# A change to a kernel

A Trainium2 kernel in Tile for eight cores. Each change is traced through the code before it is run; then its result is given, and at the end why.

## The inputs

From the reference program:

~~~python
kernel_name = 'mk_prb_d1_jaxref_r4_4adf6a'
~~~

The reference program's inputs, by name, type and shape, before any split over the cores:

~~~text
L0_attn_x: bfloat16 [1, 2048, 512]
L0_attn_x_q: bfloat16 [1, 1, 512]
L0_attn_x_k: bfloat16 [1, 1, 512]
L0_attn_x_v: bfloat16 [1, 1, 512]
L0_attn_Wq: bfloat16 [512, 512]
L0_attn_Wk: bfloat16 [512, 512]
L0_attn_Wv: bfloat16 [512, 512]
L0_attn_emb0: bfloat16 [1, 1, 512]
L0_attn_emb1: bfloat16 [1, 1, 512]
L0_ffn_Wr: bfloat16 [64, 512]
L0_ffn_router_bias: bfloat16 [64]
L0_ffn_affinity: bfloat16 [64, 4]
L0_ffn_te_W1: bfloat16 [256, 512]
L0_ffn_te_b1: bfloat16 [256]
L0_ffn_te_W2: bfloat16 [4, 256]
L0_ffn_te_b2: bfloat16 [4]
L0_ffn_Wg: bfloat16 [64, 512, 128]
L0_ffn_Wu: bfloat16 [64, 512, 128]
L0_ffn_Wd: bfloat16 [64, 128, 512]
L0_ffn_Sg: bfloat16 [2, 512, 512]
L0_ffn_Su: bfloat16 [2, 512, 512]
L0_ffn_Sd: bfloat16 [2, 512, 512]
~~~

## The kernel

This version passes the check below. Parts that the changes do not touch are left out, as marked.

~~~python
import numpy as np
import ml_dtypes
import concourse.bass as bass
from concourse import mybir
from concourse.kernels.custom_comms.mesh import (
    tile_mesh_allgather_device,
    tile_mesh_alltoall_device,
)
BF = mybir.dt.bfloat16
F32 = mybir.dt.float32
I32 = mybir.dt.int32
U32 = mybir.dt.uint32
ALU = mybir.AluOpType
ACTF = mybir.ActivationFunctionType
AX = mybir.AxisListType
ALL = [list(range(8))]
NT = 18
CAP = 288
NX = NT - 8
T = 2048
TH = 0.001
def input_shard_spec():
    return {"L0_attn_x": (None, ("core_a", "core_b", "hbm"), None)}
def kernel(tc, ins, outs):
# ... lines 25 to 30 left out
    rows = lambda a: np.tile(np.asarray(a, dtype=np.float64)[None, :], (128, 1))
# ... lines 32 to 44 left out
    def build(parts, dt):
        off, o = {}, 0
        for n, a in parts:
            off[n] = (o, a.shape[1])
            o += a.shape[1]
        return off, np.concatenate([a for _, a in parts], 1).astype(dt)
# ... lines 51 to 56 left out
    xn_own_d = nc.dram_tensor("xn_own_d", [256, 512], BF)
    ret_d = nc.dram_tensor("ret_d", [8 * CAP, 512], BF)
    xn_all_d = ret_d[0:T, :]
    rcv_d = nc.dram_tensor("rcv_d", [8 * CAP + 128, 512], BF)
    from contextlib import ExitStack
    with ExitStack() as st:
        cst = st.enter_context(tc.tile_pool(name="cst", bufs=1))
        wk = st.enter_context(tc.tile_pool(name="wk", bufs=2))
        ps = st.enter_context(tc.tile_pool(name="ps", bufs=1, space=bass.MemoryType.PSUM))
        def ps1(tag, shape, dt=F32):
            return ps.tile(list(shape), dt, tag=tag, bufs=2 if tag in "Sg" else 1, name="ps" + tag)
        def psS(shape=(128, 512), dt=F32):
            return ps1("S", shape, dt)
        turn = [0]
        def psR(shape=(128, 512), dt=F32):
            turn[0] += 1
            return ps1("Sg"[turn[0] % 2], shape, dt)
        ET = mybir.EngineType
        with tc.manual_schedule():
            def after(dma, ev):
                tc.add_manual_dep(getattr(dma, "ins", dma), getattr(ev, "ins", ev).name, mybir.DependencyInfo(mybir.DependencyClass.Sync, mybir.DependencyReason.DATA), reason="keep the DMA rings short")
            cbt = cst.tile(list(cb.shape), BF, name="cbt")
            cft = cst.tile(list(cf.shape), F32, name="cft")
            B = lambda n: cbt[:, offb[n][0]:offb[n][0] + offb[n][1]]
            C = lambda n: cft[:, offf[n][0]:offf[n][0] + offf[n][1]]
            xo = cst.tile([128, 2, 512], BF, name="xo")
            Wr_n = cst.tile([64, 512], BF, name="Wr_n")
            te1_n = cst.tile([128, 2, 512], BF, name="te1_n")
            te2_n = cst.tile([4, 256], BF, name="te2_n")
            aff = cst.tile([128, 64, 4], BF, name="aff")
            b1 = cst.tile([128, 2], BF, name="b1")
            b2 = cst.tile([128, 4], BF, name="b2")
            rb = cst.tile([128, 64], BF, name="rb")
            bef = cst.tile([1, 1024], BF, name="bef")
            ownm = cst.tile([128, 16], F32, name="ownm")
            mix = cst.tile([128, 3, 4], BF, name="mix")
            wn = {c: cst.tile([128, 4, 512], BF, name="wn" + c) for c in "qkv"}
            def load_wn(c):
                return nc.sync.dma_start(out=wn[c][:], in_=ins["L0_attn_W" + c][:, :].rearrange("(o p) d -> p o d", p=128))
            nc.sync.dma_start(out=xo[:], in_=x[0].rearrange("(i p) d -> p i d", p=128))
            nc.scalar.dma_start(out=cbt[:], in_=cb_d[:, :])
            nc.sync.dma_start(out=Wr_n[:], in_=ins["L0_ffn_Wr"][:, :])
            nc.scalar.dma_start(out=te1_n[:], in_=ins["L0_ffn_te_W1"][:, :].rearrange("(o p) d -> p o d", p=128))
            nc.sync.dma_start(out=te2_n[:], in_=ins["L0_ffn_te_W2"][:, :])
            nc.scalar.dma_start(out=cft[:], in_=cf_d[:, :])
# ... lines 102 to 107 left out
            kbt = cst.tile([65, T], BF, name="kbt")
            va = cst.tile([128, 16, 65], BF, name="va")
            zero = cst.tile([128, 512], BF, name="zero")
            nc.gpsimd.memset(zero[:], 0.0)
            nc.gpsimd.memset(kbt[64:65, :], 1.0)
            nc.gpsimd.memset(va[:, :, 64:65], 1.0)
            identb = B("ident")
            bs = cst.tile([128, 2, 6], F32, name="bs")
            mv = cst.tile([128, 2, 2], F32, name="mv")
            for i in range(2):
                nc.vector.bn_stats(bs[:, i, :], xo[:, i, :])
            for i in range(2):
                nc.vector.bn_aggr(mv[:, i, :], bs[:, i, :])
            rs = cst.tile([128, 2], F32, name="rs")
            ve = cst.tile([128, 2], F32, name="ve")
            nc.vector.tensor_scalar(ve[:], mv[:, :, 1], 1e-5, None, op0=ALU.add)
            mh = cst.tile([128, 2], F32, name="mh")
            nc.gpsimd.memset(mh[:], -0.5)
            nc.gpsimd.tensor_tensor(rs[:], ve[:], mh[:], op=ALU.pow)
            xn = cst.tile([128, 2, 512], BF, name="xn")
            for i in range(2):
                nc.vector.tensor_scalar(xn[:, i, :], xo[:, i, :], mv[:, i, 0:1], rs[:, i:i + 1], op0=ALU.subtract, op1=ALU.mult)
            xT = cst.tile([128, 4, 256], BF, name="xT")
            pt = ps1("t", [128, 4, 256], BF)
            for k in range(4):
                for i in range(2):
                    nc.tensor.transpose(pt[:, k, i * 128:(i + 1) * 128], xo[:, i, k * 128:(k + 1) * 128], identb)
            nc.scalar.copy(xT[:], pt[:])
            pw = ps1("o", [128, 4, 64], BF)
            for k in range(4):
                nc.tensor.transpose(pw[:, k, :], Wr_n[:, k * 128:(k + 1) * 128], identb[0:64, 0:64])
            WrT = cst.tile([128, 4, 64], BF, name="WrT")
            nc.vector.tensor_copy(WrT[:], pw[:])
            te1T = cst.tile([128, 4, 256], BF, name="te1T")
# ... lines 142 to 149 left out
            te2T = cst.tile([128, 2, 4], F32, name="te2T")
# ... lines 151 to 154 left out
                    nc.tensor.matmul(pm[:, k:k + 1], xn[:, i, k * 128:(k + 1) * 128], B("ones")[:, 0:1], start=(i == 0), stop=(i == 1))
            for k in range(4):
                nc.tensor.matmul(pm[:, 4 + k:5 + k], xn[:, 1, k * 128:(k + 1) * 128], identb[:, 127:128], start=True, stop=True)
            xms = cst.tile([128, 8], F32, name="xms")
            ev_xms = nc.vector.tensor_copy(xms[:], pm[:])
            xma = cst.tile([128, 8, 8], F32, name="xma")
# ... lines 161 to 166 left out
            emb = cst.tile([128, 2, 512], BF, name="emb")
            embh = cst.tile([128, 2, 64], BF, name="embh")
# ... lines 169 to 173 left out
            WgS = cst.tile([128, 2, 8, 4, 128], BF, name="WgS")
            WdS = cst.tile([128, 8, 512], BF, name="WdS")
            Sgu = cst.tile([128, 2, 2, 4, 512], BF, name="Sgu", tag="big0")
            Sg, Su = Sgu[:, 0], Sgu[:, 1]
            Sd = cst.tile([128, 2, 4, 512], BF, name="Sd")
            def load_w(w, h):
                nmn = ("Wg", "Wu")[w]
                return nc.sync.dma_start(out=WgS[:, w, h * 4:h * 4 + 4].rearrange("p e k f -> p e (k f)"), in_=ins["L0_ffn_" + nmn][bass.ds(pid * 8 + h * 4, 4), :, :].rearrange("e (p k) f -> p e (k f)", k=4))
            def load_d(h):
                return nc.sync.dma_start(out=WdS[:, h * 4:h * 4 + 4], in_=ins["L0_ffn_Wd"][bass.ds(pid * 8 + h * 4, 4), :, :].rearrange("e f d -> f e d"))
            def load_s(tl, nmn, i):
                return nc.sync.dma_start(out=tl[:, i], in_=ins["L0_ffn_" + nmn][i].rearrange("(k p) d -> p k d", p=128))
            tile_mesh_allgather_device(tc, xn_all_d, xn_own_d[:, :], replica_groups=ALL)
            xnT = cst.tile([128, 4, 257], BF, name="xnT")
# ... lines 188 to 192 left out
            mixf = cst.tile([128, 3, 4], F32, name="mixf")
            nc.vector.tensor_copy(mixf[:], mix[:])
            D = cst.tile([128, 4, 256], BF, name="D")
            inT = cst.tile([128, 3, 4, 256], BF, name="inT")
            def mixin(ci):
                for k in range(4):
                    nc.scalar.activation(inT[:, ci, k, :], D[:, k, :], ACTF.Copy, scale=mixf[:, ci, k:k + 1])
            def mixadd(ci):
                nc.vector.tensor_add(inT[:, ci, :, :], inT[:, ci, :, :], xnT[:, :, 1:257])
            wT = {c: cst.tile([128, 4, 512], BF, name=f"wT{c}") for c in "qkv"}
            def wtrans(c):
                for h in range(2):
                    ptw = psR((128, 2, 512), BF)
                    for k in range(2):
                        for o in range(4):
                            nc.tensor.transpose(ptw[:, k, o * 128:(o + 1) * 128], wn[c][:, o, (2 * h + k) * 128:(2 * h + k + 1) * 128], identb)
                    nc.scalar.copy(wT[c][:, 2 * h:2 * h + 2, :], ptw[:])
            pr = ps1("o", [128, 3, 64])
            for k in range(4):
                nc.tensor.matmul(pr[:, 2, :], B("ones"), WrT[:, k, :], start=(k == 0), stop=(k == 3))
# ... lines 213 to 215 left out
            cs = cst.tile([128, 64], F32, name="cs")
            nc.vector.tensor_copy(cs[:], pr[:, 2, :])
            Lraw = cst.tile([128, 2, 64], F32, name="Lraw")
            nm = cst.tile([128, 2], F32, name="nm")
            nc.vector.tensor_scalar(nm[:], mv[:, :, 0], -1.0, None, op0=ALU.mult)
            for i in range(2):
                tmp = wk.tile([128, 64], F32, name="tmpl")
                nc.vector.scalar_tensor_tensor(tmp[:], cs[:], nm[:, i:i + 1], pr[:, i, :], op0=ALU.mult, op1=ALU.add)
                nc.vector.tensor_scalar(Lraw[:, i, :], tmp[:], rs[:, i:i + 1], None, op0=ALU.mult)
            LBr = cst.tile([128, 2, 64], F32, name="LBr")
# ... lines 226 to 228 left out
            xmT = cst.tile([128, 4], F32, name="xmT")
            nc.vector.tensor_reduce(out=xmT[:], in_=xma[:, :, 0:4].rearrange("p r k -> p k r"), axis=AX.X, op=ALU.add)
            xmh = cst.tile([128, 2, 4], BF, name="xmh")
            nc.vector.tensor_copy(xmh[:, 0, :], xmT[:])
            nc.vector.tensor_sub(xmh[:, 1, :], xmT[:], xmh[:, 0, :])
            prv = cst.tile([128, 4, 8], F32, name="prv")
            nc.vector.tensor_tensor(prv[:], xma[:, :, 4:8].rearrange("p r k -> p k r"), ownm[:, 8:16].unsqueeze(1).to_broadcast([128, 4, 8]), op=ALU.mult)
            with nc.allow_low_precision("one nonzero term"):
                nc.vector.tensor_reduce(out=xnT[:, :, 0], in_=prv[:], axis=AX.X, op=ALU.add)
            nc.vector.tensor_sub(D[:], xnT[:, :, 0:256], xnT[:, :, 1:257])
            ph = ps1("t", [128, 2])
# ... lines 240 to 243 left out
            h1 = cst.tile([128, 2, 128], F32, name="h1")
            for o in range(2):
                nc.scalar.activation(h1[:, o, :], ph[:, o:o + 1].to_broadcast([128, 128]), ACTF.Gelu, bias=b1[:, o:o + 1], scale=1.0 / T)
            pz = ps1("t", [128, 4])
            for o in range(2):
                nc.tensor.matmul(pz[:], h1[:, o, :], te2T[:, o, :], start=(o == 0), stop=(o == 1))
            mixin(0)
            z = cst.tile([128, 4], F32, name="z")
            ev_z = nc.vector.tensor_add(z[:], pz[:], b2[:])
            zm = cst.tile([128, 4], F32, name="zm")
            nc.vector.tensor_reduce(out=zm[:, 0:1], in_=z[:], axis=AX.X, op=ALU.max, negate=True)
            nc.scalar.activation(z[:], z[:], ACTF.Exp, bias=zm[:, 0:1], accum_out=zm[:, 1:2])
            mixadd(0)
            wtrans("k")
            mixin(1)
            nc.vector.reciprocal(zm[:, 2:3], zm[:, 1:2])
            nc.vector.tensor_scalar(z[:], z[:], zm[:, 2:3], 0.5, op0=ALU.mult, op1=ALU.mult)
            dom = cst.tile([128, 64], F32, name="dom")
            nc.vector.tensor_scalar(dom[:], aff[:, :, 0], z[:, 0:1], None, op0=ALU.mult)
            for n in range(1, 4):
                nc.vector.scalar_tensor_tensor(dom[:], aff[:, :, n], z[:, n:n + 1], dom[:], op0=ALU.mult, op1=ALU.add)
            after(load_wn("v"), ev_z)
            qks = cst.tile([128, 8, 256], BF, name="qks")
            qks4 = qks[:].rearrange("p (m two) t -> p two m t", two=2)
            def qk(ci, c):
                for h in range(2):
                    pq = psR((128, 2, 256))
                    for m in range(2):
                        for k in range(4):
                            nc.tensor.matmul(pq[:, m, :], wT[c][:, k, (2 * h + m) * 128:(2 * h + m + 1) * 128], inT[:, ci, k, :], start=(k == 0), stop=(k == 3))
                    for two in range(2):
                        nc.scalar.copy(qks4[ci * 64:(ci + 1) * 64, two, 2 * h:2 * h + 2], pq[two * 64:(two + 1) * 64])
            qk(0, "q")
            LB = cst.tile([128, 2, 64], F32, name="LB")
            nc.vector.tensor_tensor(LB[:], LBr[:], bc2(dom[:]), op=ALU.add)
            v8 = cst.tile([128, 2, 8], F32, name="v8")
            rep = cst.tile([128, 2, 64], F32, name="rep")
            for i in range(2):
                nc.vector.max(v8[:, i, :], LB[:, i, :])
            nc.vector.memset(v8[:, :, 4:8], 3.0e38)
            for i in range(2):
                nc.vector.match_replace(out=rep[:, i, :], in_to_replace=v8[:, i, :], in_values=LB[:, i, :], imm_value=-3.0e38)
            M = cst.tile([128, 2, 64], BF, name="M")
            nc.vector.tensor_tensor(M[:], LB[:], rep[:], op=ALU.is_gt)
            pk = ps1("y", [128, 3, 64])
            for i in range(2):
                nc.tensor.matmul(pk[:, 0, :], B("ones"), M[:, i, :], start=(i == 0), stop=(i == 1))
            cown = cst.tile([1, 64], BF, name="cown")
            nc.vector.tensor_copy(cown[:], pk[0:1, 0, :])
            cnt = cst.tile([1, 8, 64], BF, name="cnt")
            tile_mesh_allgather_device(tc, cnt[:], cown[:], "R p e -> S p R e", replica_groups=ALL)
            nc.tensor.matmul(pk[:, 1, :], B("ustr"), M[:, 0, :], start=True, stop=True)
            nc.tensor.matmul(pk[:, 2, :], B("ones"), M[:, 0, :], start=True, stop=False)
            nc.tensor.matmul(pk[:, 2, :], B("ustr"), M[:, 1, :], start=False, stop=True)
            pb = ps1("t", [128, 2, 64])
            inc = cst.tile([128, 2, 64], BF, name="inc")
            Mf = M[:].rearrange("p i e -> p (i e)")
            incf = inc[:].rearrange("p i e -> p (i e)")
            nc.vector.tensor_tensor_scan(incf, B("rm64"), Mf, 0.0, op0=ALU.mult, op1=ALU.add)
            rk = cst.tile([128, 3, 64], F32, name="rk")
            nc.vector.tensor_copy(rk[:], pk[:])
            nc.vector.tensor_mul(incf, incf, Mf)
            mixadd(1)
            qk(1, "k")
            mixin(2)
            wtrans("v")
            A = cst.tile([128, 8, 256], BF, name="A", tag="te1T")
            tile_mesh_alltoall_device(tc, A[:], qks[:], "R p S t -> S p R t", replica_groups=ALL)
            loc = cst.tile([128, 64], F32, name="loc")
            nc.vector.tensor_tensor_scan(loc[:], B("rm8"), rk[:, 0, :], 0.0, op0=ALU.mult, op1=ALU.add)
            nc.vector.tensor_sub(loc[:], loc[:], rk[:, 0, :])
            Qp = cst.tile([128, 2, 64], F32, name="Qp")
            nc.vector.tensor_tensor(Qp[:], rk[:, 1:3, :], bc2(loc[:]), op=ALU.add)
            nc.vector.tensor_scalar(Qp[:], Qp[:], 511.0, -256.0, op0=ALU.min, op1=ALU.add)
            def pick(dst, src):
                for i in range(2):
                    for j in range(4):
                        junk = wk.tile([128, 64], F32, name="junk", bufs=4)
                        nc.vector.scalar_tensor_tensor(junk[:], inc[:, i, :], float(j + 1), src[:, i, :], op0=ALU.is_equal, op1=ALU.mult, accum_out=dst[:, i * 4 + j:i * 4 + j + 1])
            w8 = lambda n, dt=F32: cst.tile([128, 8], dt, name=n)
            embm = cst.tile([128, 512], F32, name="embm", tag="te1_n")
            base = cst.tile([128, 2, 512], F32, name="base", tag="wTv")
            mixadd(2)
            for w in range(2):
                for r in range(8):
                    nc.tensor.matmul(pb[:, w, :], B("ones")[0:1, :] if w else bef[:, r * 128:(r + 1) * 128], cnt[:, r, :], start=(r == 0), stop=(r == 7))
            nti = cst.tile([128, 2, 64], I32, name="nti")
            ev_cnt = nc.vector.tensor_scalar(nti[:, 0, :], pb[:, 1, :], 127.0, None, op0=ALU.add)
            after(load_s(Sg, "Sg", 0), ev_cnt)
            nc.vector.tensor_scalar(nti[:, 1, :], nti[:, 0, :], 7, None, op0=ALU.arith_shift_right)
            ntx = cst.tile([128, 64], F32, name="ntx")
            nc.vector.tensor_scalar(ntx[:], nti[:, 1, :], -1.0, 0.0, op0=ALU.add, op1=ALU.max)
            gr = cst.tile([128, 2, 64], F32, name="gr")
            nc.vector.tensor_tensor(gr[:], rk[:, 1:3, :], bc2(pb[:, 0, :]), op=ALU.add)
            Xi = cst.tile([128, 64], F32, name="Xi")
            nc.vector.tensor_tensor_scan(Xi[:], B("rm8"), ntx[:], 0.0, op0=ALU.mult, op1=ALU.add)
            dd = cst.tile([128, 64], F32, name="dd")
# ... lines 341 to 343 left out
            tt = cst.tile([128, 2, 64], F32, name="tt")
# ... lines 345 to 347 left out
            nc.vector.scalar_tensor_tensor(tt[:], Qp[:], 65536.0, tt[:], op0=ALU.mult, op1=ALU.add)
            load_s(Su, "Su", 0)
            pj = w8("pj")
            pick(pj, tt)
            pji = cst.tile([128, 5, 8], I32, name="pji")
# ... lines 353 to 357 left out
            hl = cst.tile([128, 4, 8], F32, name="hl")
# ... lines 359 to 361 left out
            nc.vector.tensor_scalar(ovq[:], hl[:, 2, :], CAP - 256.0, 1.0e6, op0=ALU.is_ge, op1=ALU.mult)
            nc.vector.tensor_scalar(v1[:], hl[:, 2, :], 0.0, -2.0, op0=ALU.is_ge, op1=ALU.mult)
            nc.vector.tensor_add(hl[:, 0, :], hl[:, 0, :], ovq[:])
            nc.vector.scalar_tensor_tensor(v1[:], v1[:], 1.0, C("tl1"), op0=ALU.add, op1=ALU.mult)
            hb = cst.tile([128, 4, 8], BF, name="hb")
            nc.vector.tensor_copy(hb[:, 1, :], hl[:, 1, :])
            nc.vector.tensor_copy(hb[:, 2, :], v1[:])
            nc.vector.tensor_copy(hb[:, 3, :], v2)
            vs = cst.tile([128, 2, 512], BF, name="vs", tag="xT")
            for i in range(2):
                pv_ = psR()
                for k in range(4):
                    nc.tensor.matmul(pv_[:], inT[:, 2, k, i * 128:(i + 1) * 128], wT["v"][:, k, :], start=(k == 0), stop=(k == 3))
                nc.scalar.activation(vs[:, i, :], pv_[:], ACTF.Tanh, scale=0.5)
            tile_mesh_alltoall_device(tc, va[:].rearrange("p (r i) f -> p r i f", i=2)[:, :, :, 0:64], vs[:], "R p i (S f) -> S p R i f", replica_groups=ALL)
            shg = cst.tile([128, 8, 256], BF, name="shg", tag="wTk")
            shu = cst.tile([128, 8, 2, 256], BF, name="shu")
            def shared_in(m):
                pg = psR((128, 2, 256))
                for w, tl in ((0, Sg), (1, Su)):
                    for k in range(4):
                        nc.tensor.matmul(pg[:, w, :], tl[:, m // 4, k, (m % 4) * 128:(m % 4 + 1) * 128], xnT[:, k, 1:257], start=(k == 0), stop=(k == 3))
                nc.scalar.activation(shg[:, m, :], pg[:, 0, :], ACTF.Tanh, scale=0.5)
                nc.scalar.copy(shu[:, m], pg[:])
            for m in range(4):
                shared_in(m)
            load_s(Sg, "Sg", 1)
            after(load_s(Su, "Su", 1), ev_hl)
            load_w(0, 0)
            oh0 = cst.tile([128, 8, 128], BF, name="oh0", tag="D")
            oh = cst.tile([128, 2, 8, 128], BF, name="oh", tag="wnv")
            hoh = cst.tile([128, 8, 8 * NT], BF, name="hoh", tag="bef")
            ptb = ps1("o", [128, 2, 8 * NT])
            b8 = lambda ap, n: ap.unsqueeze(2).to_broadcast([128, 8, n])
            nc.vector.tensor_tensor(oh0[:], B("iota128").unsqueeze(1).to_broadcast([128, 8, 128]), b8(hb[:, 1, :], 128), op=ALU.is_equal)
            nc.vector.tensor_tensor(oh[:, 0], oh0[:], b8(hb[:, 2, :], 128), op=ALU.mult)
            nc.vector.tensor_tensor(oh[:, 1], oh0[:], b8(hb[:, 3, :], 128), op=ALU.mult)
            for c in range(8):
                (nc.gpsimd if c % 2 else nc.vector).tensor_scalar(hoh[:, c, :], C("iotahi"), hl[:, 0, c:c + 1], None, op0=ALU.is_equal)
            for w in range(2):
                for c in range(8):
                    nc.tensor.matmul(ptb[:, w, :], oh[:, w, c, :], hoh[:, c, :], start=(c == 0), stop=(c == 7))
            tb = cst.tile([128, 8, 2, NT], BF, name="tb")
            nc.vector.tensor_copy(tb[:].rearrange("p s w n -> p w s n"), ptb[:].rearrange("p w (s n) -> p w s n", s=8))
            rt = cst.tile([128, 8, 2, NT], BF, name="rt")
            tile_mesh_alltoall_device(tc, rt[:].rearrange("p r v n -> p r (v n)"), tb[:].rearrange("p s v n -> p s (v n)"), "R p S f -> S p R f", replica_groups=ALL)
            Af = A[:].rearrange("p r t -> p (r t)")
            hold = cst.tile([128, T], BF, name="hold", tag="wnq")
            up = cst.tile([128, T], BF, name="up", tag="wnk")
            nc.vector.tensor_scalar(hold[:], Af, -TH, -0.5, op0=ALU.is_ge, op1=ALU.add)
            nc.vector.tensor_scalar(up[:], Af, TH, -0.5, op0=ALU.is_gt, op1=ALU.add)
            for m in range(4, 8):
                shared_in(m)
            Xo = cst.tile([128, 8, 8], F32, name="Xo")
            nc.vector.tensor_tensor(Xo[:], Xi[:].rearrange("p (c e) -> p e c", c=8), ownm[:, 0:8].unsqueeze(1).to_broadcast([128, 8, 8]), op=ALU.mult)
            Xow = w8("Xow")
            nc.vector.tensor_reduce(out=Xow[:], in_=Xo[:], axis=AX.X, op=ALU.add)
            tec = cst.tile([128, NX, 8], F32, name="tec")
            nc.vector.tensor_tensor(tec[:], C("iotx").unsqueeze(2).to_broadcast([128, NX, 8]), Xow[:].unsqueeze(1).to_broadcast([128, NX, 8]), op=ALU.is_ge)
            tef = cst.tile([128, NX], F32, name="tef")
            nc.vector.tensor_reduce(out=tef[:], in_=tec[:], axis=AX.X, op=ALU.add)
            tei = cst.tile([128, NX], I32, name="tei")
            nc.vector.tensor_scalar(tei[:], tef[:], 7.0, None, op0=ALU.min)
            wn_ = lambda n, dt=F32: cst.tile([128, NT], dt, name=n)
            nz = cst.tile([128, 8, NT], F32, name="nz")
            ev_nz = nc.vector.scalar_tensor_tensor(nz[:], rt[:, :, 0, :], 0.0, C("src256").unsqueeze(2).to_broadcast([128, 8, NT]), op0=ALU.not_equal, op1=ALU.mult)
            so, s1, s2, ab = wn_("so"), wn_("s1"), wn_("s2"), wn_("ab")
            nc.vector.tensor_reduce(out=so[:], in_=nz[:].rearrange("p r n -> p n r"), axis=AX.X, op=ALU.add)
            nc.vector.tensor_reduce(out=s1[:], in_=rt[:, :, 0, :].rearrange("p r n -> p n r"), axis=AX.X, op=ALU.add)
            nc.vector.scalar_tensor_tensor(ab[:], s1[:], -1.0, s1[:], op0=ALU.mult, op1=ALU.max)
            nc.vector.tensor_scalar(ab[:], ab[:], -1.0, 0.0, op0=ALU.add, op1=ALU.max)
            gidx, sidx = wn_("gidx", I32), wn_("sidx", I32)
            ev_g = nc.vector.tensor_tensor(gidx[:], ab[:], so[:], op=ALU.add)
            nc.vector.tensor_reduce(out=s2[:], in_=rt[:, :, 1, :].rearrange("p r n -> p n r"), axis=AX.X, op=ALU.add)
            nc.vector.scalar_tensor_tensor(s2[:], so[:], CAP / 256.0, s2[:], op0=ALU.mult, op1=ALU.add)
            neg_ = wn_("neg_")
            nc.vector.tensor_scalar(neg_[:], s1[:], 0.0, 256.0, op0=ALU.is_lt, op1=ALU.mult)
            nc.vector.tensor_add(s2[:], s2[:], neg_[:])
            pad_ = wn_("pad_")
            nc.vector.tensor_scalar(pad_[:], s1[:], 0.0, 100000.0, op0=ALU.is_equal, op1=ALU.mult)
            nc.vector.tensor_add(sidx[:], s2[:], pad_[:])
            after(load_w(1, 0), ev_nz)
            load_d(0)
            xgs = []
            for s in range(NT):
                xg = cst.tile([128, 512], BF, name=f"xg{s}")
                ev = nc.gpsimd.indirect_dma_start(out=xg[:], out_offset=None, in_=ret_d[:, :], in_offset=bass.IndirectOffsetOnAxis(ap=gidx[:, s:s + 1], axis=0))
                xgs.append(xg)
                if s == 3:
                    after(load_w(0, 1), ev)
                if s == 5:
                    after(load_w(1, 1), ev)
                if s == 7:
                    after(load_d(1), ev)
                if s in (11, 15):
                    after(load_s(Sd, "Sd", s == 15), ev)
            nc.vector.tensor_tensor(embm[:], emb[:, 0, :], emb[:, 1, :], op=ALU.add)
            for i in range(2):
                nc.vector.scalar_tensor_tensor(base[:, i, :], embm[:], 0.5, xo[:, i, :], op0=ALU.mult, op1=ALU.add)
            bits = cst.tile([128, T], BF, name="bits", tag="inT")
            nc.vector.tensor_tensor_scan(bits[:], up[:], hold[:], -0.5, op0=ALU.max, op1=ALU.min)
            def ffn(s0):
                pair = (s0, s0 + 1)
                wgv, wdv = {}, {}
                for s in pair:
                    if s < 8:
                        wgv[s] = lambda w, k, s=s: WgS[:, w, s, k, :]
                        wdv[s] = WdS[:, s, :]
                    else:
                        ev = nc.tensor.value_load(tei[0:1, s - 8:s - 7], min_val=0, max_val=7)
                        wgv[s] = lambda w, k, ev=ev: WgS[:, w, bass.ds(ev, 1), k, :].rearrange("p a f -> p (a f)")
                        wdv[s] = WdS[:, bass.ds(ev, 1), :].rearrange("p a d -> p (a d)")
                ptx = ps1("t", [128, 2, 4, 128], BF)
                for b, s in enumerate(pair):
                    xgk = xgs[s][:].rearrange("s (p k) -> s k p", k=4)
                    for k in range(4):
                        nc.tensor.transpose(ptx[:, b, k, :], xgk[:, k, :], identb)
                xgT = wk.tile([128, 2, 4, 128], BF, name="xgT", bufs=2)
                nc.vector.tensor_copy(xgT[:, 0], ptx[:, 0])
                nc.scalar.copy(xgT[:, 1], ptx[:, 1])
                pg = ps1("g", [128, 2, 2, 128])
                for b, s in enumerate(pair):
                    for w in range(2):
                        for k in range(4):
                            nc.tensor.matmul(pg[:, w, b, :], wgv[s](w, k), xgT[:, b, k, :], start=(k == 0), stop=(k == 3))
                th = wk.tile([128, 2, 128], F32, name="the", bufs=3)
                nc.scalar.activation(th[:], pg[:, 0], ACTF.Tanh, scale=0.5)
                nc.vector.scalar_tensor_tensor(th[:], th[:], 1.0, pg[:, 0], op0=ALU.add, op1=ALU.mult)
                hT = wk.tile([128, 2, 128], BF, name="hT", bufs=3)
                nc.vector.tensor_tensor(hT[:], th[:], pg[:, 1], op=ALU.mult)
                py = ps1("y", [128, 2, 512])
                ye = wk.tile([128, 2, 512], BF, name="ye", bufs=3)
                for b, s in enumerate(pair):
                    nc.tensor.matmul(py[:, b, :], hT[:, b, :], wdv[s], start=True, stop=True)
                    (nc.scalar.copy if b else nc.vector.tensor_copy)(ye[:, b, :], py[:, b, :])
                for b, s in enumerate(pair):
                    ins_ = nc.gpsimd.indirect_dma_start(out=ret_d[:, :], out_offset=bass.IndirectOffsetOnAxis(ap=sidx[:, s:s + 1], axis=0), in_=ye[:, b, :], in_offset=None, bounds_check=8 * CAP - 1, oob_is_err=False)
                    ins_ = getattr(ins_, "ins", ins_)
                    if s:
                        tc.declare_no_dep(ins_, group="ret", reason="the slots of different tiles return to different rows")
                    tc.add_to_no_dep_group("ret", ins_)
            ffn(0)
            qb = bits[0:65]
            nc.vector.tensor_copy(kbt[0:64, :], bits[64:128, :])
            kb = kbt[:]
            nc.scalar.activation(bits[64:65, :], bits[64:65, :], ACTF.Copy, scale=0.0)
            hm = cst.tile([128, 2, 8], I32, name="hm")
            ovf = w8("ovf")
            nc.vector.tensor_scalar(hm[:, 0, :], pji[:, 1, :], 63, None, op0=ALU.bitwise_and)
            nc.vector.tensor_scalar(hm[:, 1, :], pji[:, 1, :], 6, None, op0=ALU.arith_shift_right)
            nc.vector.tensor_scalar(ovf[:], hm[:, 0, :], float(NT), None, op0=ALU.is_ge)
            nc.vector.tensor_tensor(ovf[:], ovf[:], ovq[:], op=ALU.max)
            nc.vector.tensor_scalar(ovf[:], ovf[:], 1.0, None, op0=ALU.min)
            am = cst.tile([128, 3], F32, name="am")
            nc.vector.tensor_reduce(out=am[:, 0:1], in_=ovf[:], axis=AX.X, op=ALU.max)
            nc.vector.tensor_reduce(out=am[:, 1:2], in_=bits[:], axis=AX.X, op=ALU.max, apply_absolute_value=True)
            nc.vector.tensor_scalar(am[:, 1:2], am[:, 1:2], 0.5, 1.0, op0=ALU.is_le, op1=ALU.subtract)
            bad = cst.tile([128, 1], BF, name="bad")
            nc.vector.tensor_tensor(bad[:], am[:, 0:1], am[:, 1:2], op=ALU.subtract)
            pbad = ps1("o", [1, 1])
            nc.tensor.matmul(pbad[:], bad[:], B("ones")[:, 0:1], start=True, stop=True)
            badi = cst.tile([1, 1], I32, name="badi")
            nc.vector.tensor_scalar(badi[:], pbad[:], 0.0, None, op0=ALU.is_gt)
            ffn(2)
            bv = nc.values_load(badi[0:1, 0:1], engines=[ET.PE, ET.Activation, ET.DVE, ET.SP, ET.Pool], min_val=0, max_val=1)
            with tc.If(bv > 0):
                mx = cst.tile([128, 16, 4], F32, name="mx")
                nc.vector.memset(mx[:], -3.0e38)
                fbt = cst.tile([128, 8192], BF, name="fbt", tag="big0")
                ml = fbt[:, 4096:4096 + 16 * 65].rearrange("p (a b) -> p a b", a=16)
                fw = fbt[:, 0:1024].rearrange("p (w k f) -> p w k f", w=2, k=4)
                fd = fbt[:, 1024:1536]
                fh = fbt[:, 1536:1792]
                nc.vector.memset(ml, 0.0)
                for tt_ in range(16):
                    for c in range(tt_ // 4 + 1):
                        w = min(512, (tt_ + 1) * 128 - c * 512)
                        diag = c == tt_ // 4
                        pS = psS()
                        nc.tensor.matmul(pS[:, 0:w], qb[0:64, tt_ * 128:(tt_ + 1) * 128], kb[0:64, c * 512:c * 512 + w], start=True, stop=not diag)
                        if diag:
                            nc.tensor.matmul(pS[:, w - 128:w], B("neg"), identb, start=False, stop=True)
                        nc.vector.tensor_reduce(out=mx[:, tt_, c:c + 1], in_=pS[:, 0:w], axis=AX.X, op=ALU.max)
                mx1 = cst.tile([128, 16], F32, name="mx1")
                nc.vector.tensor_reduce(out=mx1[:], in_=mx[:], axis=AX.X, op=ALU.max)
                nc.vector.tensor_scalar(ml[:, :, 64], mx1[:], -1.0, None, op0=ALU.mult)
                for tt_ in range(16):
                    pS = psS()
                    nc.tensor.matmul(pS[0:65, 0:128], ml[:, tt_, :], identb, start=True, stop=True)
                    nc.vector.tensor_copy(qb[64:65, tt_ * 128:(tt_ + 1) * 128], pS[64:65, 0:128])
                fL = cst.tile([128, 2, 64], F32, name="fL")
                fE = cst.tile([128, 2, 64], F32, name="fE")
                fn = cst.tile([128, 2, 4], F32, name="fn")
                fo = cst.tile([128, 2, 64], F32, name="fo")
                nc.vector.tensor_tensor(fL[:], Lraw[:], bc2(dom[:]), op=ALU.add)
                nc.vector.tensor_reduce(out=fn[:, :, 0], in_=fL[:], axis=AX.X, op=ALU.max, negate=True)
                for i in range(2):
                    nc.scalar.activation(fE[:, i, :], fL[:, i, :], ACTF.Exp, bias=fn[:, i, 0:1], accum_out=fn[:, i, 1:2])
                    nc.vector.scalar_tensor_tensor(fE[:, i, :], fE[:, i, :], 1.0, M[:, i, :], op0=ALU.mult, op1=ALU.mult, accum_out=fn[:, i, 2:3])
                nc.vector.scalar_tensor_tensor(fn[:, :, 3], fn[:, :, 1], 1e-8, fn[:, :, 2], op0=ALU.mult, op1=ALU.add)
# ... lines 562 to 569 left out
                ft = cst.tile([128, 256], F32, name="ft")
# ... lines 571 to 586 left out
        with tc.manual_schedule(engines={ET.Pool, ET.SP}):
# ... lines 588 to 590 left out
            dE = cst.tile([128, 64], F32, name="dE")
            nc.vector.tensor_tensor(dE[:], embh[:, 1, :], embh[:, 0, :], op=ALU.subtract)
            atrs = []
            def attention(i):
                att = cst.tile([128, 8, 64], BF, name=f"att{i}")
                for g in range(2):
                    po = ps1("o", [65, 512])
                    njt = 8 * g + 7 + i
                    for jt in range(njt):
                        b0 = max(0, -((8 * g + i - jt) // 2))
                        lo = b0 * 128
                        w = 512 - lo
                        diag = 8 * g + 2 * b0 + i == jt
                        pS = psS()
                        nc.tensor.matmul(pS[:, 0:w], kb[:, jt * 128:(jt + 1) * 128], qt[:, g, b0:4, i, :], start=True, stop=not diag)
                        if diag:
                            nc.tensor.matmul(pS[:, 0:128], identb, B("neg"), start=False, stop=True)
                        Pt = wk.tile([128, 512], BF, name="Pt", bufs=4)
                        nc.scalar.activation(Pt[:, 0:w], pS[:, 0:w], ACTF.Exp, scale=4.0)
                        nc.tensor.matmul(po[:, lo:512], va[:, jt, :], Pt[:, 0:w], start=(jt == 0), stop=(jt == njt - 1))
                    oT = wk.tile([65, 512], BF, name="oT")
                    nc.vector.tensor_copy(oT[:], po[:])
                    pot = ps1("o", [128, 4, 66], BF)
                    for b in range(4):
                        nc.tensor.transpose(pot[:, b, 0:65], oT[:, b * 128:(b + 1) * 128], identb[0:65, 0:65])
                    rd = wk.tile([128, 4], F32, name="rd")
                    nc.vector.reciprocal(rd[:], pot[:, :, 64])
                    nc.vector.tensor_scalar(rd[:], rd[:], 0.5, None, op0=ALU.mult)
                    for b in range(4):
                        nc.vector.scalar_tensor_tensor(att[:, g * 4 + b, :], pot[:, b, 0:64], rd[:, b:b + 1], dE[:], op0=ALU.mult, op1=ALU.mult)
                return att
            att0 = attention(0)
            L = cst.tile([128, 2, 64], F32, name="L")
            nc.vector.tensor_tensor(L[:], Lraw[:], bc2(dom[:]), op=ALU.add)
            nmx = cst.tile([128, 2, 4], F32, name="nmx")
            nc.vector.tensor_reduce(out=nmx[:, :, 0], in_=L[:], axis=AX.X, op=ALU.max, negate=True)
            E = cst.tile([128, 2, 64], F32, name="E")
            sE = cst.tile([128, 2, 64], F32, name="sE")
            wj = w8("wj")
            for i in range(2):
                nc.scalar.activation(E[:, i, :], L[:, i, :], ACTF.Exp, bias=nmx[:, i, 0:1], accum_out=nmx[:, i, 1:2])
                nc.vector.scalar_tensor_tensor(sE[:, i, :], E[:, i, :], 1.0, M[:, i, :], op0=ALU.mult, op1=ALU.mult, accum_out=nmx[:, i, 2:3])
            pick(wj, sE)
# ... lines 634 to 636 left out
            nov, rrow = w8("nov"), w8("rrow")
            nc.vector.scalar_tensor_tensor(rrow[:], hm[:, 1, :], float(CAP), hl[:, 2, :], op0=ALU.mult, op1=ALU.add)
            nc.vector.tensor_scalar(rrow[:], rrow[:], 256.0, None, op0=ALU.add)
            nc.vector.tensor_scalar(nov[:], ovf[:], -1.0, 1.0, op0=ALU.mult, op1=ALU.add)
# ... lines 641 to 645 left out
            dg = cst.tile([128, 8, 128], BF, name="dg", tag="xn")
# ... lines 647 to 650 left out
            for c in range(8):
                rg = cst.tile([128, 512], BF, name=f"rg{c}", tag=f"xg{c}")
                nc.gpsimd.indirect_dma_start(out=rg[:], out_offset=None, in_=rcv_d[:, :], in_offset=bass.IndirectOffsetOnAxis(ap=rri[:, c:c + 1], axis=0))
                rgs.append(rg)
            hsT = cst.tile([128, 8, 256], BF, name="hsT", tag="wTq")
# ... lines 656 to 658 left out
            ga = cst.tile([128, 2, 8, 512], BF, name="ga", tag="big0")
            def finish(i, att):
# ... lines 661 to 669 left out
                atr = cst.tile([128, 8, 64], BF, name=f"atr{i}")
                tile_mesh_alltoall_device(tc, atr[:], att[:], "R p S f -> S p R f", replica_groups=ALL)
                fin = cst.tile([128, 512], BF, name=f"fin{i}")
# ... lines 673 to 679 left out
~~~

## The check

Each version is built for the chip and then run in the instruction-level simulator with its race detector on. The run must end, and the outputs must be finite and agree with the reference within bounds. A version can fail by a data race, a semaphore race, a deadlock, NaN or inf, wrong values, a read of memory that it has not written, or a refusal by the build. The simulator fills memory that was never written with NaN and refuses most reads of bytes that still belong to an earlier tile. Tile gives a tile its slot at its first write; tiles of one tag take their slots in the order in which the code first writes them, while other ready work may be reordered; a deadlock over slots is found when the kernel is built. The race detector takes semaphore waits and drains, with what follows from them, as order. Queue order serves between TensorE's matmuls and transposes, except in the row-tile case below; on another engine it does not order a compute instruction's write after an earlier compute instruction's read, whatever the distance. It also counts as data races, when nothing orders them, two engines on one PSUM bank and 32-partition quadrant, reads included; two matmuls from different row tiles of one tiling mode into one bank and quadrant; and two Pool instructions in which different Q7 cores both read or both write the same 16 partitions, the cores being counted from each operand's start partition. A wait on an engine's compute instruction covers its earlier compute instructions. Most reads of SBUF or PSUM bytes last written under another tensor's name are refused, padding included.

## Change 1, to the kernel above

~~~diff
--- before.py
+++ after.py
@@ -112,6 +112,9 @@
             nc.gpsimd.memset(kbt[64:65, :], 1.0)
             nc.gpsimd.memset(va[:, :, 64:65], 1.0)
             identb = B("ident")
+            warm = cst.tile([1, 2], F32, name="warm")
+            nc.gpsimd.memset(warm[:], 0.0)
+            nc.scalar.activation(warm[:, 0:1], warm[:, 0:1], ACTF.Gelu)
             bs = cst.tile([128, 2, 6], F32, name="bs")
             mv = cst.tile([128, 2, 2], F32, name="mv")
             for i in range(2):
@@ -247,13 +250,13 @@
             pz = ps1("t", [128, 4])
             for o in range(2):
                 nc.tensor.matmul(pz[:], h1[:, o, :], te2T[:, o, :], start=(o == 0), stop=(o == 1))
-            mixin(0)
+            nc.scalar.activation(warm[:, 1:2], warm[:, 1:2], ACTF.Exp)
             z = cst.tile([128, 4], F32, name="z")
             ev_z = nc.vector.tensor_add(z[:], pz[:], b2[:])
             zm = cst.tile([128, 4], F32, name="zm")
             nc.vector.tensor_reduce(out=zm[:, 0:1], in_=z[:], axis=AX.X, op=ALU.max, negate=True)
             nc.scalar.activation(z[:], z[:], ACTF.Exp, bias=zm[:, 0:1], accum_out=zm[:, 1:2])
-            mixadd(0)
+            mixin(0)
             wtrans("k")
             mixin(1)
             nc.vector.reciprocal(zm[:, 2:3], zm[:, 1:2])
@@ -262,6 +265,7 @@
             nc.vector.tensor_scalar(dom[:], aff[:, :, 0], z[:, 0:1], None, op0=ALU.mult)
             for n in range(1, 4):
                 nc.vector.scalar_tensor_tensor(dom[:], aff[:, :, n], z[:, n:n + 1], dom[:], op0=ALU.mult, op1=ALU.add)
+            mixadd(0)
             after(load_wn("v"), ev_z)
             qks = cst.tile([128, 8, 256], BF, name="qks")
             qks4 = qks[:].rearrange("p (m two) t -> p two m t", two=2)
@@ -290,6 +294,8 @@
                 nc.tensor.matmul(pk[:, 0, :], B("ones"), M[:, i, :], start=(i == 0), stop=(i == 1))
             cown = cst.tile([1, 64], BF, name="cown")
             nc.vector.tensor_copy(cown[:], pk[0:1, 0, :])
+            embm = cst.tile([128, 512], F32, name="embm")
+            base = cst.tile([128, 2, 512], F32, name="base")
             cnt = cst.tile([1, 8, 64], BF, name="cnt")
             tile_mesh_allgather_device(tc, cnt[:], cown[:], "R p e -> S p R e", replica_groups=ALL)
             nc.tensor.matmul(pk[:, 1, :], B("ustr"), M[:, 0, :], start=True, stop=True)
@@ -303,6 +309,9 @@
             rk = cst.tile([128, 3, 64], F32, name="rk")
             nc.vector.tensor_copy(rk[:], pk[:])
             nc.vector.tensor_mul(incf, incf, Mf)
+            for w in range(2):
+                for r in range(8):
+                    nc.tensor.matmul(pb[:, w, :], B("ones")[0:1, :] if w else bef[:, r * 128:(r + 1) * 128], cnt[:, r, :], start=(r == 0), stop=(r == 7))
             mixadd(1)
             qk(1, "k")
             mixin(2)
@@ -321,12 +330,7 @@
                         junk = wk.tile([128, 64], F32, name="junk", bufs=4)
                         nc.vector.scalar_tensor_tensor(junk[:], inc[:, i, :], float(j + 1), src[:, i, :], op0=ALU.is_equal, op1=ALU.mult, accum_out=dst[:, i * 4 + j:i * 4 + j + 1])
             w8 = lambda n, dt=F32: cst.tile([128, 8], dt, name=n)
-            embm = cst.tile([128, 512], F32, name="embm", tag="te1_n")
-            base = cst.tile([128, 2, 512], F32, name="base", tag="wTv")
             mixadd(2)
-            for w in range(2):
-                for r in range(8):
-                    nc.tensor.matmul(pb[:, w, :], B("ones")[0:1, :] if w else bef[:, r * 128:(r + 1) * 128], cnt[:, r, :], start=(r == 0), stop=(r == 7))
             nti = cst.tile([128, 2, 64], I32, name="nti")
             ev_cnt = nc.vector.tensor_scalar(nti[:, 0, :], pb[:, 1, :], 127.0, None, op0=ALU.add)
             after(load_s(Sg, "Sg", 0), ev_cnt)
@@ -385,9 +389,9 @@
                 nc.scalar.copy(shu[:, m], pg[:])
             for m in range(4):
                 shared_in(m)
-            load_s(Sg, "Sg", 1)
-            after(load_s(Su, "Su", 1), ev_hl)
             load_w(0, 0)
+            after(load_w(1, 0), ev_hl)
+            load_d(0)
             oh0 = cst.tile([128, 8, 128], BF, name="oh0", tag="D")
             oh = cst.tile([128, 2, 8, 128], BF, name="oh", tag="wnv")
             hoh = cst.tile([128, 8, 8 * NT], BF, name="hoh", tag="bef")
@@ -397,7 +401,7 @@
             nc.vector.tensor_tensor(oh[:, 0], oh0[:], b8(hb[:, 2, :], 128), op=ALU.mult)
             nc.vector.tensor_tensor(oh[:, 1], oh0[:], b8(hb[:, 3, :], 128), op=ALU.mult)
             for c in range(8):
-                (nc.gpsimd if c % 2 else nc.vector).tensor_scalar(hoh[:, c, :], C("iotahi"), hl[:, 0, c:c + 1], None, op0=ALU.is_equal)
+                (nc.gpsimd if c in (1, 3, 5) else nc.vector).tensor_scalar(hoh[:, c, :], C("iotahi"), hl[:, 0, c:c + 1], None, op0=ALU.is_equal)
             for w in range(2):
                 for c in range(8):
                     nc.tensor.matmul(ptb[:, w, :], oh[:, w, c, :], hoh[:, c, :], start=(c == 0), stop=(c == 7))
@@ -405,13 +409,15 @@
             nc.vector.tensor_copy(tb[:].rearrange("p s w n -> p w s n"), ptb[:].rearrange("p w (s n) -> p w s n", s=8))
             rt = cst.tile([128, 8, 2, NT], BF, name="rt")
             tile_mesh_alltoall_device(tc, rt[:].rearrange("p r v n -> p r (v n)"), tb[:].rearrange("p s v n -> p s (v n)"), "R p S f -> S p R f", replica_groups=ALL)
+            nc.gpsimd.tensor_tensor(embm[:], emb[:, 0, :], emb[:, 1, :], op=ALU.add)
+            nc.gpsimd.tensor_scalar(embm[:], embm[:], 0.5, None, op0=ALU.mult)
+            for i in range(2):
+                nc.gpsimd.tensor_tensor(base[:, i, :], embm[:], xo[:, i, :], op=ALU.add)
             Af = A[:].rearrange("p r t -> p (r t)")
             hold = cst.tile([128, T], BF, name="hold", tag="wnq")
             up = cst.tile([128, T], BF, name="up", tag="wnk")
             nc.vector.tensor_scalar(hold[:], Af, -TH, -0.5, op0=ALU.is_ge, op1=ALU.add)
             nc.vector.tensor_scalar(up[:], Af, TH, -0.5, op0=ALU.is_gt, op1=ALU.add)
-            for m in range(4, 8):
-                shared_in(m)
             Xo = cst.tile([128, 8, 8], F32, name="Xo")
             nc.vector.tensor_tensor(Xo[:], Xi[:].rearrange("p (c e) -> p e c", c=8), ownm[:, 0:8].unsqueeze(1).to_broadcast([128, 8, 8]), op=ALU.mult)
             Xow = w8("Xow")
@@ -440,24 +446,20 @@
             pad_ = wn_("pad_")
             nc.vector.tensor_scalar(pad_[:], s1[:], 0.0, 100000.0, op0=ALU.is_equal, op1=ALU.mult)
             nc.vector.tensor_add(sidx[:], s2[:], pad_[:])
-            after(load_w(1, 0), ev_nz)
-            load_d(0)
+            after(load_w(0, 1), ev_nz)
             xgs = []
             for s in range(NT):
                 xg = cst.tile([128, 512], BF, name=f"xg{s}")
                 ev = nc.gpsimd.indirect_dma_start(out=xg[:], out_offset=None, in_=ret_d[:, :], in_offset=bass.IndirectOffsetOnAxis(ap=gidx[:, s:s + 1], axis=0))
                 xgs.append(xg)
+                if s == 1:
+                    after(load_w(1, 1), ev)
                 if s == 3:
-                    after(load_w(0, 1), ev)
-                if s == 5:
-                    after(load_w(1, 1), ev)
-                if s == 7:
                     after(load_d(1), ev)
-                if s in (11, 15):
+                if s in (7, 9):
+                    after(load_s((Sg, Su)[s == 9], ("Sg", "Su")[s == 9], 1), ev)
+                if s in (13, 15):
                     after(load_s(Sd, "Sd", s == 15), ev)
-            nc.vector.tensor_tensor(embm[:], emb[:, 0, :], emb[:, 1, :], op=ALU.add)
-            for i in range(2):
-                nc.vector.scalar_tensor_tensor(base[:, i, :], embm[:], 0.5, xo[:, i, :], op0=ALU.mult, op1=ALU.add)
             bits = cst.tile([128, T], BF, name="bits", tag="inT")
             nc.vector.tensor_tensor_scan(bits[:], up[:], hold[:], -0.5, op0=ALU.max, op1=ALU.min)
             def ffn(s0):
@@ -477,7 +479,7 @@
                     for k in range(4):
                         nc.tensor.transpose(ptx[:, b, k, :], xgk[:, k, :], identb)
                 xgT = wk.tile([128, 2, 4, 128], BF, name="xgT", bufs=2)
-                nc.vector.tensor_copy(xgT[:, 0], ptx[:, 0])
+                (nc.scalar.copy if s0 == 0 else nc.vector.tensor_copy)(xgT[:, 0], ptx[:, 0])
                 nc.scalar.copy(xgT[:, 1], ptx[:, 1])
                 pg = ps1("g", [128, 2, 2, 128])
                 for b, s in enumerate(pair):
@@ -500,11 +502,10 @@
                     if s:
                         tc.declare_no_dep(ins_, group="ret", reason="the slots of different tiles return to different rows")
                     tc.add_to_no_dep_group("ret", ins_)
-            ffn(0)
             qb = bits[0:65]
             nc.vector.tensor_copy(kbt[0:64, :], bits[64:128, :])
             kb = kbt[:]
-            nc.scalar.activation(bits[64:65, :], bits[64:65, :], ACTF.Copy, scale=0.0)
+            ffn(0)
             hm = cst.tile([128, 2, 8], I32, name="hm")
             ovf = w8("ovf")
             nc.vector.tensor_scalar(hm[:, 0, :], pji[:, 1, :], 63, None, op0=ALU.bitwise_and)
@@ -515,6 +516,7 @@
             am = cst.tile([128, 3], F32, name="am")
             nc.vector.tensor_reduce(out=am[:, 0:1], in_=ovf[:], axis=AX.X, op=ALU.max)
             nc.vector.tensor_reduce(out=am[:, 1:2], in_=bits[:], axis=AX.X, op=ALU.max, apply_absolute_value=True)
+            nc.vector.tensor_scalar(bits[64:65, :], bits[64:65, :], 0.0, None, op0=ALU.mult)
             nc.vector.tensor_scalar(am[:, 1:2], am[:, 1:2], 0.5, 1.0, op0=ALU.is_le, op1=ALU.subtract)
             bad = cst.tile([128, 1], BF, name="bad")
             nc.vector.tensor_tensor(bad[:], am[:, 0:1], am[:, 1:2], op=ALU.subtract)
@@ -527,12 +529,12 @@
             with tc.If(bv > 0):
                 mx = cst.tile([128, 16, 4], F32, name="mx")
                 nc.vector.memset(mx[:], -3.0e38)
-                fbt = cst.tile([128, 8192], BF, name="fbt", tag="big0")
-                ml = fbt[:, 4096:4096 + 16 * 65].rearrange("p (a b) -> p a b", a=16)
+                fbt = cst.tile([128, 1792], BF, name="fbt", tag="wnq")
+                ml = cst.tile([128, 16, 65], BF, name="ml", tag="qks")
                 fw = fbt[:, 0:1024].rearrange("p (w k f) -> p w k f", w=2, k=4)
                 fd = fbt[:, 1024:1536]
                 fh = fbt[:, 1536:1792]
-                nc.vector.memset(ml, 0.0)
+                nc.vector.memset(ml[:], 0.0)
                 for tt_ in range(16):
                     for c in range(tt_ // 4 + 1):
                         w = min(512, (tt_ + 1) * 128 - c * 512)
@@ -619,6 +621,8 @@
                     for b in range(4):
                         nc.vector.scalar_tensor_tensor(att[:, g * 4 + b, :], pot[:, b, 0:64], rd[:, b:b + 1], dE[:], op0=ALU.mult, op1=ALU.mult)
                 return att
+            for m in range(4, 8):
+                shared_in(m)
             att0 = attention(0)
             L = cst.tile([128, 2, 64], F32, name="L")
             nc.vector.tensor_tensor(L[:], Lraw[:], bc2(dom[:]), op=ALU.add)
~~~

### Trace

1. The hunks in order.
 - New tile `warm` [1,2] F32: a Pool memset, then a ScalarE Gelu on column 0.
 - A ScalarE Exp on `warm` column 1; `mixin(0)` moves behind the softmax Exp and `mixadd(0)` behind `dom`.
 - `embm` and `base` lose tags `te1_n` and `wTv`.
 - The `pb` matmuls (PSUM tag `t`) move above `mixadd(1)`/`qk(1,"k")`.
 - Loads are reordered: `load_w(0,0)`, `load_w(1,0)`, `load_d(0)` go early; half 1 of `Sg`/`Su` goes into the gather loop at s=7 and s=9.
 - `hoh` column 7 goes to VectorE.
 - `embm`/`base` arithmetic goes to Pool, before the gathers.
 - `shared_in(4..7)` moves behind the If.
 - `xgT[:,0]` is copied by ScalarE for s0=0.
 - `ffn(0)` goes behind the `kbt` copy.
 - Zeroing of `bits[64:65]` goes to VectorE, behind the abs-max.
 - `fbt` shrinks to 1792 columns on tag `wnq`; `ml` is its own tile on tag `qks`.

2. `warm`. Is column 1 read unwritten? `nc.gpsimd.memset(warm[:], 0.0)` writes both columns under that name before either activation. Both activations are in place on one partition of SBUF: Gelu(0)=0, Exp(0)=1, finite. Nothing else reads the tile. Extra table switches cost time only. Closed by the memset.

3. `mixin(0)`/`mixadd(0)`. `mixadd(0)` adds `xnT` to `inT[:,0]`, so it must follow `mixin(0)` and precede `qk(0,"q")`. New code order: Exp of z, `mixin(0)`, `wtrans("k")`, `mixin(1)`, reciprocal, `dom`, `mixadd(0)`, `qk(0,"q")`. The order holds, and no consumer of `inT[:,0]` lies between. D's slot is not taken until `oh0` (tag `D`), later than `mixin(2)`.

4. `pb`. The first write moves up to just after `rk`. Tag `t` has one slot. Its previous tile is `pz`, last read by `ev_z`, which stands earlier. The next visible `t` tile is `ptx` in `ffn`; `pb` is read by `nti` and `gr` before it. Between new and old places, `qk` and `wtrans` use `psR`, that is tags S and g. Inside the bank, the `pb[:,0]` group of 8 finishes at r=7 before `pb[:,1]` starts at r=0, so the second group's clearing of the bits breaks no open sum.
 Could PE now wait for ever? TensorE stands at `cnt[:, r, :]` until the allgather lands, with `qk(1,"k")` behind it. The allgather needs `cown` from each core, which needs only `pk[:,0]`, already issued on PE. The alltoall of `qks` needs `qk(1)` but comes after the allgather in code. No cycle. `bef` is read earlier than before, and `hoh` (tag `bef`) is still written later.

5. `embm`, `base`. First write: `nc.gpsimd.tensor_tensor(embm[:], emb[:, 0, :], emb[:, 1, :]...)`. Inputs are SBUF BF tiles, the output SBUF F32; Pool needs no PSUM here. Then the scaling by 0.5 in place, then `embm + xo` for i=0 and 1, giving 0.5(e0+e1)+xo, the old formula. All operands start at partition 0, so each Q7 core stays in its own 16 partitions; the Trainium skill's warning about cores reading another core's output does not apply. Dependences are tracked per tile. `emb` gets its data in left-out lines before this point, and `xo` has no visible later writer.
 Space: 2048+4096 bytes plus a padded `warm`, about 6 KiB. The visible large tiles come to roughly 180 KiB against about 208 KiB usable; constants are left out, so the total cannot be formed exactly, but the distance seems ample.

6. Loads. `load_w(0,0)`, then `load_w(1,0)` waiting on `ev_hl`, then `load_d(0)`: these first write `WgS[:, 0, 0:4]`, `WgS[:, 1, 0:4]` and `WdS[:, 0:4]`. `load_w(0,1)` waits on `ev_nz`, s=1 gives `load_w(1,1)`, s=3 `load_d(1)`, s=7 `Sg` half 1, s=9 `Su` half 1, s=13 `Sd` half 0, s=15 `Sd` half 1. Every half of every tile is loaded exactly once. `(Sg, Su)[s == 9]` gives `Sg` at 7 and `Su` at 9, with matching names. Half 1 does not overlap half 0, read by `shared_in(0..3)`. The gathers need only `gidx` and the DRAM rows; none waits on SP's later loads, so SP's waits are met.

7. `hoh`: c=1,3,5 on Pool and the other five on VectorE; all 8 columns are written, with the same operands. Closed.

8. `shared_in(4..7)` behind the If. Does something take `Sgu` first? `Sgu` holds tag `big0`. Formerly `fbt` took that slot inside the If; had it stayed, its write would wait on reads placed later in code. The diff moves `fbt` to `wnq`. The next `big0` tile is `ga`, declared after `att0` and so behind these reads. m=4..7 reads `tl[:, 1, k, ...]`, loaded at s=7 and s=9. `xnT` has its own tag and no visible later owner. `shg`/`shu` keep their slots; their consumers around `hsT` come after. PSUM comes from tags S and g, two slots each; with py's two banks and one each for t and o the total is 2+2+1+1+2=8, unchanged. Four calls keep the parity of `turn`. This block orders only Pool and SP by hand; slots of one tag follow code order, and the next `big0` tile, `ga`, comes behind these reads, so no slot cycle over `big0` appears.

9. `fbt`, `ml`. `fbt` is 1792×2=3584 bytes in the 4096-byte `wnq` slot. The previous owner `hold` is last read by the `bits` scan, before the If. `fh` ends at 1536+256=1792, in range. `ml` is 16×65×2=2080 bytes in the 4096-byte slot of `qks`, whose reader is the alltoall into A, which must land before `bits` can exist. `nc.vector.memset(ml[:], 0.0)` writes all of it; column 64 is then replaced; uses `ml[:, :, 64]` and `ml[:, tt_, :]` fit a tile. Parts of the fallback are left out; nothing printed reads `fbt` beyond 1792.

10. `ffn(0)` and `xgT`. For s0=0 both halves go through `nc.scalar.copy` from the one `ptx` bank after the transposes; PSUM reading by ScalarE is legal, and one reading engine lessens bank sharing. `ffn(0)` still precedes `ffn(2)`, so the first member of group "ret" is still added at s=0.

11. `bits`. Does the abs-max now see a different row 64? Scan values are ±0.5, so the maximum is 0.5 and `is_le 0.5` minus 1 gives 0; formerly row 64 gave 0 and the same result. Zeroing comes after the `kbt[0:64]` copy and after the reduce. Is the write after a read on VectorE a race? Queue order would not serve, but Tile tracks write-after-read on `bits` and emits the wait. The product ±0.5×0.0 is ±0, so row 64 times the ones row of `kbt` adds zero. Input and output share partition 64. `attention` and the fallback's `qb[64:65]` write come later. Closed by the place of the line before the If.

12. Weighing. `finish` and the lines around `hsT` are partly left out, so the use of `base`, `shg` and `shu` is unseen; their values are as before. The riskiest new access is the read of `Sgu` half 1 in `shared_in(4..7)` across the If, closed by `fbt` taking `tag="wnq"` and `ga` coming later. Remaining doubt lies in SBUF space and the left-out fallback lines. The forecast is a pass.

Verdict before the run: it passes the check (chance of passing: 83 in 100).

### Result

The version passed the check.

## Why change 1 passed

A near version deadlocked:

~~~text
concourse.bass_interp.DeadlockException: Deadlock detected!
Tile fbt_927 (needed by I-924, BassTileConditionalBlock from kernel.py::532) is waiting for a slot of tag 'big0' of pool 'cst' (bufs=1); all of that tag's slots are held by Sgu_232.
If the tiles on a line above must be live at the same time, raise bufs= for their tag or give some of them another tag.
Core 0, ins I-1182, InstTileBarrier from kernel.py::591 deadlocked waiting for instruction I-924, BassTileConditionalBlock from kernel.py::532 to start in instruction I-1182
[cut]
~~~

From that version to this one:

~~~diff
--- before.py
+++ after.py
@@ -506,9 +506,5 @@
             nc.vector.tensor_copy(kbt[0:64, :], bits[64:128, :])
             kb = kbt[:]
-            fold = cst.tile([128, 1024], BF, name="fold", tag="wnk")
-            nc.vector.tensor_tensor(fold[:], bits[:, 0:1024], bits[:, 1024:2048], op=ALU.abs_max)
-            nc.vector.tensor_scalar(bits[64:65, :], bits[64:65, :], 0.0, None, op0=ALU.mult)
             ffn(0)
-            nc.vector.tensor_tensor(fold[:, 0:512], fold[:, 0:512], fold[:, 512:1024], op=ALU.abs_max)
             hm = cst.tile([128, 2, 8], I32, name="hm")
             ovf = w8("ovf")
@@ -520,5 +516,6 @@
             am = cst.tile([128, 3], F32, name="am")
             nc.vector.tensor_reduce(out=am[:, 0:1], in_=ovf[:], axis=AX.X, op=ALU.max)
-            nc.vector.tensor_reduce(out=am[:, 1:2], in_=fold[:, 0:512], axis=AX.X, op=ALU.max, apply_absolute_value=True)
+            nc.vector.tensor_reduce(out=am[:, 1:2], in_=bits[:], axis=AX.X, op=ALU.max, apply_absolute_value=True)
+            nc.vector.tensor_scalar(bits[64:65, :], bits[64:65, :], 0.0, None, op0=ALU.mult)
             nc.vector.tensor_scalar(am[:, 1:2], am[:, 1:2], 0.5, 1.0, op0=ALU.is_le, op1=ALU.subtract)
             bad = cst.tile([128, 1], BF, name="bad")
@@ -533,10 +530,10 @@
                 mx = cst.tile([128, 16, 4], F32, name="mx")
                 nc.vector.memset(mx[:], -3.0e38)
-                fbt = cst.tile([128, 8192], BF, name="fbt", tag="big0")
-                ml = fbt[:, 4096:4096 + 16 * 65].rearrange("p (a b) -> p a b", a=16)
+                fbt = cst.tile([128, 1792], BF, name="fbt", tag="wnq")
+                ml = cst.tile([128, 16, 65], BF, name="ml", tag="qks")
                 fw = fbt[:, 0:1024].rearrange("p (w k f) -> p w k f", w=2, k=4)
                 fd = fbt[:, 1024:1536]
                 fh = fbt[:, 1536:1792]
-                nc.vector.memset(ml, 0.0)
+                nc.vector.memset(ml[:], 0.0)
                 for tt_ in range(16):
                     for c in range(tt_ // 4 + 1):
~~~

The riskiest edit moves `shared_in(4..7)` behind `with tc.If(bv > 0)`. Those calls read `tl[:, m // 4, k, ...]` from `Sg` and `Su`, which are views of `Sgu` with `tag="big0"`, and tag `big0` has one slot. In the passing version nothing inside the If asks for that slot: `fbt = cst.tile([128, 1792], BF, name="fbt", tag="wnq")` takes the slot last held by `hold`, and `ml` takes the slot of `qks`. Both of those earlier tiles have their visible readers before the If. The next printed `big0` tile is `ga`, declared after `shared_in(4..7)`.

The near version keeps `fbt` as `[128, 8192]` on `big0`. Its message says that `fbt_927`, needed by the conditional block, waits for a slot of `big0` held by `Sgu_232`. `Sgu` can be released only after `shared_in(4..7)`, which the code places behind the If, while a `InstTileBarrier` is reported waiting for the If to start. The message names the holder, not its readers. That the late readers kept `Sgu` live follows from the code: the lines that differ leave `shared_in(4..7)` behind the If in both versions, and the other lines that differ drop `fold`, whose tag `wnk` the message does not name, and move the zeroing of `bits[64:65]` behind the reduce. The deciding rule, one slot per tag until the old tile's last access, comes from the code and the message. In the kernel before the change the same `fbt` line was protected because `shared_in(4..7)` stood before the If.

On a chip. No chip run of this version is shown, and a pass in the simulator leaves that open.

The trace in hindsight. The forecast was right. Step 8 decided it: it asked whether "something" takes `Sgu` first, and named `fbt`'s move to `wnq` and `ga` coming later. Step 9 checked the new slots: 3584 and 2080 bytes, each within 4096, recounted. Step 9's ground for `qks` is weak: that data has landed in A on this core does not by itself show that the reads of this core's `qks` have ended. The slot is safe because Tile frees it only after all accesses to `qks`. Step 8 says "This block orders only Pool and SP by hand"; that is the later block, where `shared_in(4..7)` now stands, so it holds for them, while the first block is `tc.manual_schedule()` without a list. The result settles the doubts about space and the left-out fallback lines as far as the check goes; both rested on unseen lines.

To carry over. When readers of a tile move behind a conditional block, check every tile that the block first writes under the same single-slot tag, since the block then waits for readers that come after it.
